# A change to a kernel

A Trainium2 kernel in raw Bass. Each change is traced through the code before it is run; then its result is given, and at the end why.

## The inputs

From the reference program:

~~~python
kernel_name = 'mk_hybrid_d1_jaxref_r8_a42d21'
~~~

The reference program's inputs, by name, type and shape:

~~~text
L0_attn_a_u: float32 [16, 256, 128]
L0_attn_a_W_in: float32 [548, 128]
L0_attn_a_conv_w: float32 [288, 1, 4]
L0_attn_a_conv_b: float32 [288]
L0_attn_a_dt_bias: float32 [4]
L0_attn_a_A_log: float32 [4]
L0_attn_a_D: float32 [4]
L0_attn_a_norm_w: float32 [256]
L0_attn_a_W_out: float32 [128, 256]
L0_attn_b_Win: float32 [512, 128]
L0_attn_b_A_log: float32 [256, 16]
L0_attn_b_WB: float32 [16, 128]
L0_attn_b_WC: float32 [16, 128]
L0_attn_b_Wdt: float32 [256, 128]
L0_attn_b_bdt: float32 [256]
L0_attn_b_dt_bias: float32 [256]
L0_attn_b_gamma: float32 [256]
L0_attn_b_beta: float32 [256]
L0_attn_b_Wout: float32 [128, 256]
L0_ffn_wqkv: float32 [2, 128, 1536]
L0_ffn_q_scale: float32 [2, 64]
L0_ffn_k_scale: float32 [2, 64]
L0_ffn_wo: float32 [2, 512, 128]
L0_ffn_ln_g: float32 [2, 128]
L0_ffn_ln_b: float32 [2, 128]
L0_ffn_w1: float32 [2, 128, 682]
L0_ffn_b1: float32 [2, 682]
L0_ffn_w2: float32 [2, 341, 128]
L0_ffn_b2: float32 [2, 128]
~~~

## The kernel

This version passes the check below. Parts that the changes do not touch are left out, as marked.

~~~python
import numpy as np
import concourse.bass as bass
from concourse import mybir
from contextlib import ExitStack
D, SEQ, BATCH = 128, 256, 16
NT = 2 * SEQ
PAIRS = BATCH // 2
NTOK = BATCH * SEQ
HEADS, DH, WINDOW, DEPTH = 8, 64, 64, 2
INNER = HEADS * DH
HID = 341
HID_TILES = [(0, 128), (128, 128), (256, HID - 256)]
# ... lines 13 to 18 left out
SS_SCALE = 2.0 ** 32
SS_FLOOR = 2.0 ** -63
LN_UNSCALE = 16 * float(np.log(2.0))
NORM_CLIP = 1e12
EPS = 1e-5
def layout(sizes):
    at, out = 0, {}
# ... lines 26 to 35 left out
REST, N_REST = layout(
# ... lines 37 to 40 left out
BF, N_BF = layout([("ident16", 128), ("band", 384), ("causal", 384), ("sel", 32 * 128)])
def program(nc, x_in, first_in, rest_in, bf_in, out):
    f32, bf16 = mybir.dt.float32, mybir.dt.bfloat16
    ACT, ALU, AX = mybir.ActivationFunctionType, mybir.AluOpType, mybir.AxisListType
    ctx = ExitStack()
    with ctx:
        def sb(name, shape, dt=f32):
            return ctx.enter_context(nc.sbuf_tensor(name, shape, dt))
        def sem(name):
            return ctx.enter_context(nc.semaphore(name))
        X = sb("X", [128, NTOK])
# ... lines 52 to 54 left out
        def F(name, a=0, b=None, p=128):
            at, n = FIRST[name]
            return first[0:p, at + a:at + (n if b is None else b)]
        def W(name, a=0, b=None, p0=0, p=128):
            at, n = REST[name]
            return rest[p0:p, at + a:at + (n if b is None else b)]
# ... lines 61 to 66 left out
        def shared(phase, shape):
            at = used.get(phase, 0)
            n = int(np.prod(shape[1:]))
            used[phase] = at + n
            assert used[phase] <= ARENA
            a = arena[0:shape[0], at:at + n]
            if len(shape) == 3:
                a = a.rearrange("p (a b) -> p a b", a=shape[1])
            if len(shape) == 4:
                a = a.rearrange("p (a b c) -> p a b c", a=shape[1], b=shape[2])
            return a
        psum = ctx.enter_context(nc.psum_tensor("psum", [128, 8, 512], f32))
        bank = [psum[:, k, :] for k in range(8)]
        STAT = bank[7]
        XC = sb("XC", [128, NT])
        CEN = sb("CEN", [128, NT])
        LSQ = sb("LSQ", [128, NT])
        LLOG = LRS = LSQ
        CEN2 = sb("CEN2", [128, NT])
        LSQ2 = sb("LSQ2", [128, NT])
# ... lines 87 to 96 left out
            nc.tensor.matmul(STAT, F("mean128"), src, start=True, stop=True).then_inc(ln_mean, 1)
            pe.wait_ge(ln_sq, n + 1)
            nc.tensor.matmul(STAT, F("mean128"), LSQ[:, :], start=True, stop=True).then_inc(ln_var, 1)
# ... lines 100 to 112 left out
        def pair(t):
            return t[:, :].rearrange("p (b t) -> p b t", b=2)
        eps_col = sb("eps_col", [128, 1])
        floor_col = sb("floor_col", [128, 1])
        unscale_col = sb("unscale_col", [128, 1])
# ... lines 118 to 123 left out
        tab = sb("tab", [128, DEPTH, 2, 4, DH])
        b1f = sb("b1f", [128, DEPTH, 6])
# ... lines 126 to 133 left out
        XN = sb("XN", [128, 2, SEQ + CONV - 1])
# ... lines 135 to 144 left out
        Y = shared("ssd", [128, 2, NT])
        YS = shared("ssd", [128, 2, NT])
# ... lines 147 to 165 left out
        a_log = sem("a_log")
        a_rs = sem("a_rs")
        a_yn = sem("a_yn")
# ... lines 169 to 197 stand in the diff
        f_rc = sem("f_rc")
        f_p = sem("f_p")
        f_ptp = sem("f_ptp")
        f_pta = sem("f_pta")
        f_ptd = sem("f_ptd")
        f_pv = sem("f_pv")
        f_oe = sem("f_oe")
        f_at = sem("f_at")
        f_r1 = sem("f_r1")
        f_g = sem("f_g")
        f_ge = sem("f_ge")
        f_a = sem("f_a")
        f_ga = sem("f_ga")
        f_ff = sem("f_ff")
        f_r2 = sem("f_r2")
# ... lines 213 to 221 stand in the diff
        f_sc = sem("f_sc")
        f_prod = sem("f_prod")
        f_rope = sem("f_rope")
# ... lines 225 to 230 stand in the diff
                    sem(f"{tag}_{x}") for x in ("ready", "mean", "cen", "sq", "var", "log", "rs", "out"))
        inner, outer = Norm("fi"), Norm("fo")
        used["mamba"] = used["ssd"]
        XI = shared("mamba", [128, 2, NT])
        SPB = shared("mamba", [128, 4, 2, NT])
        U = shared("mamba", [128, 2, NT])
# ... lines 237 to 272 left out
        m_out = sem("m_out")
        m_x = sem("m_x")
        out_done = sem("out_done")
# ... lines 276 to 310 stand in the diff
            sp_.dma_start(X[:, :], x_in).then_inc(in_x, 16)
            sp_.dma_start(tabs16[:, :], bf_in).then_inc(in_first, 16)
            sp_.dma_start(rest[:, :], rest_in).then_inc(in_rest, 16)
            with sp_.Fori(0, PAIRS) as i:
                sp_.wait_ge(f_x, i + (PAIRS + 1))
                sp_.dma_start(out[:, bass.ds(i * NT, NT)], X[:, bass.ds(i * NT, NT)]).then_inc(out_done, 16)
            sp_.wait_ge(out_done, 16 * PAIRS)
        @block.gpsimd
        def _(pool):
            pool.wait_ge(in_first, 32)
            with pool.Fori(0, PAIRS) as i:
                pool.wait_ge(a_adt, i + 1)
                for q in range(8):
                    b, h = divmod(q, SSD_HEADS)
                    if q >= 2:
                        pool.wait_ge(a_seg, i * 8 + (q - 1))
                    a = adt[:, :].rearrange("p (b t h) -> p b t h", b=2, t=2)[:, b, :, h:h + 1]
                    nc.gpsimd.tensor_tensor(AM[:, q % 2, 0:2, :], F("strict").rearrange("p (t s) -> p t s", t=2),
# ... lines 329 to 349 stand in the diff
                    for hf in range(2):
                        k = 2 * s + hf
                        pool.wait_ge(m_rg, i * 32 + (k + 1))
                        if k == 0:
                            pool.wait_ge(m_u, i + 1)
# ... lines 355 to 360 stand in the diff
            mm = nc.tensor.matmul
            pe.wait_ge(in_first, 32)
            pe.wait_ge(pre_a, 1)
            with pe.Fori(0, PAIRS) as i:
                ln_pe(pe, i + LN_A, XC[:, :])
                pe.wait_ge(ln_out, i + (LN_A + 1))
                for tt in range(4):
                    b, t = divmod(tt, 2)
                    last = mm(bank[5][:, 4 * tt:4 * tt + 4], XN[:, b, 3 + 128 * t:131 + 128 * t],
                              F("a_win", 544, 548), start=True, stop=True)
                last.then_inc(a_dt, 1)
                for k in range(2):
                    for c in range(CONV):
                        last = mm(bank[2 + k][:, :], convW[:, c, 128 * k:128 * k + 128], XN[:, :, c:c + SEQ],
                                  start=c == 0, stop=c == CONV - 1)
                    last.then_inc(a_z, 1)
                for k, dst in ((0, bank[4]), (1, bank[6])):
                    for c in range(CONV):
                        last = mm(dst[0:NS, :], convW[:, c, 256 + NS * k:256 + NS * (k + 1)], XN[:, :, c:c + SEQ],
# ... lines 380 to 420 left out
                for k in range(2):
                    last = mm(STAT, F("mean256"), YS[:, k, :], start=k == 0, stop=k == 1)
                last.then_inc(a_ms, 1)
                pe.wait_ge(a_yn, i * 2 + 2)
                for k in range(2):
                    last = mm(STAT, F("a_wout", 128 * k, 128 * k + 128), Y[:, k, :], start=k == 0, stop=k == 1)
# ... lines 427 to 429 left out
            for l in range(DEPTH):
                for g in range(2):
                    for m, (at, size) in enumerate(HID_TILES):
                        mm(bank[0][0:size, 8 * l + 3 * g + m:8 * l + 3 * g + m + 1],
                           W(f"w1{l}", HID * g + at, HID * g + at + size), W(f"lb{l}"), start=True, stop=True)
            for k in range(2):
                last = mm(bank[0][:, 16:17], W("b_wout", 128 * k, 128 * k + 128), W("b_beta", k, k + 1),
# ... lines 437 to 577 stand in the diff
            with pe.Fori(0, PAIRS) as i:
                ln_pe(pe, i + LN_M, XC[:, :])
                pe.wait_ge(ln_out, i + (LN_M + 1))
                for k in range(2):
                    mm(bank[k][:, :], W("b_wdt", 128 * k, 128 * k + 128), HN[:, :], start=True, stop=True).then_inc(m_pr, 1)
                for k in range(4):
                    mm(bank[2 + k][:, :], W("b_win", 128 * k, 128 * k + 128), HN[:, :], start=True, stop=True).then_inc(m_pr, 1)
# ... lines 585 to 617 left out
        def _(act):
# ... lines 619 to 624 left out
            with act.Fori(0, PAIRS) as i:
# ... lines 626 to 643 left out
                for q in range(8):
# ... lines 645 to 647 left out
                    A(LM[:, q % 2, :], bank[q % 2][:, 0:384], ACT.Exp).then_inc(a_lm, 1)
                for k in range(2):
                    act.wait_ge(a_yg, i * 2 + (k + 1))
                    A(YS[:, k, :], Y[:, k, :], ACT.Square).then_inc(a_ysq, 1)
                act.wait_ge(a_ms, i + 1)
                A(LLOG[:, :], STAT, ACT.Ln, bias=eps_col[:, :]).then_inc(a_log, 1)
# ... lines 654 to 674 stand in the diff
            def inverse_root(norm, wait, variance, root):
                wait(norm.var)
                A(root, variance, ACT.Ln, bias=eps_col[:, :]).then_inc(norm.log, 1)
# ... lines 678 to 743 stand in the diff
            layers_act(0)
            with act.Fori(0, PAIRS) as i:
# ... lines 746 to 789 left out
        def _(dve):
# ... lines 791 to 873 left out
            for k in range(2):
                TS(W("b_wout", 128 * k, 128 * k + 128), W("b_wout", 128 * k, 128 * k + 128), W("b_gamma", k, k + 1),
                   None, ALU.mult)
            TT(dt_bias_b[:, :], W("b_bdt"), W("b_dtb"), ALU.add)
            TS(sg_bias[:, :], W("b_alog"), -1.0, float(np.log(2.0)), ALU.mult, ALU.add)
            TS(th_bias[:, :], W("b_alog"), -0.5, float(0.5 * np.log(2.0)), ALU.mult, ALU.add).then_inc(pre_b, 1)
# ... lines 880 to 909 stand in the diff
            def normalise(norm, wait, centred, root, dst):
# ... lines 911 to 1001 stand in the diff
            dve.wait_ge(f_x, PAIRS)
            with dve.Fori(0, PAIRS) as i:
                xs = X[:, bass.ds(i * NT, NT)]
                v.tensor_copy(XC[:, :], xs).then_inc(ln_in, 1)
                dve.wait_ge(ln_in, i + (LN_M + 1))
                ln_dve(dve, i + LN_M, XC[:, :], pair(HN))
# ... lines 1008 to 1090 left out
    half = np.arange(0, DH, 2, dtype=np.float32)
# ... lines 1092 to 1095 left out
    scale = base[None, :] ** ((t.astype(np.float64) - SEQ // 2) / (WINDOW // 2))[:, None]
    cos, sin = np.cos(freqs), np.sin(freqs)
# ... lines 1098 to 1113 left out
        for part in range(3):
# ... lines 1115 to 1120 left out
    for name, (at, n) in sizes.items():
# ... lines 1122 to 1131 left out
    A = {k[10:]: a for k, a in g.items() if k.startswith("L0_attn_a_")}
# ... lines 1133 to 1145 left out
        w2 = np.zeros((3 * 128, D), np.float32)
# ... lines 1147 to 1166 left out
~~~

## The check

Each version is built for the chip and then run in the instruction-level simulator with its race detector on. The run must end, and the outputs must be finite and agree with the reference within bounds. A version can fail by a data race, a semaphore race, a deadlock, NaN or inf, wrong values, a read of memory that it has not written, or a refusal by the build. The simulator fills memory that was never written with NaN and refuses most reads of bytes that still belong to an earlier tile.

## Change 1, to the kernel above

~~~diff
--- before.py
+++ after.py
@@ -169,29 +169,29 @@
         a_out = sem("a_out")
         a_x = sem("a_x")
         SLOTS = DEPTH * PAIRS
-        R = shared("layers", [128, 2, NT])
+        R = shared("layers", [128, NTOK])
         QKT = [shared("layers", [128, 8, NT]) for _ in range(2)]
         VT = [shared("layers", [128, 4, INNER]) for _ in range(2)]
-        OT = [shared("layers", [128, 4, NT]) for _ in range(2)]
+        OT = shared("layers", [128, 4, NT])
         HA = sb("HA", [128, NT])
         HF = sb("HF", [128, NT])
         HN = sb("HN", [128, NT])
-        SQ = shared("layers", [128, 2, INNER])
+        SQN = shared("layers", [128, 2, INNER])
         CQ = shared("layers", [128, 2, INNER])
-        SQN = shared("layers", [128, 2, INNER])
-        QK = shared("layers", [128, 2, 2 * INNER])
-        SS = sb("SS", [128, 2, 16])
-        SL = sb("SL", [128, 2, 16])
-        SR = sb("SR", [128, 2, 16])
-        SC = sb("SC", [128, 2, 16])
+        SS = sb("SS", [128, 2, HEADS])
+        SL = sb("SL", [128, 2, HEADS])
+        SR = sb("SR", [128, 2, HEADS])
+        SC = sb("SC", [128, 2, HEADS])
         NB = sb("NB", [128, 2, 2])
         LS = sb("LS", [128, 2, 2])
         RC = sb("RC", [128, 2, 2])
         P = sb("P", [128, 2, 384])
         PT = shared("layers", [128, 2, 384])
         GE = shared("layers", [128, 3, NT])
-        S_BANK, P_BANK, O_BANK, D_BANK = (0, 1), (2, 3), 4, (5, 6)
-        qk_bank = psum[:, 5:7, :]
+        S_BANK, P_BANK, O_BANK = (0, 1), 2, 4
+        QK_BANK = (5, 6)
+        V_BANK = bank[3]
+        HID_BANK = ((V_BANK, STAT, V_BANK), (STAT, V_BANK, STAT))
         f_sim = sem("f_sim")
         f_nb = sem("f_nb")
         f_exp = sem("f_exp")
@@ -213,9 +213,7 @@
         f_x = sem("f_x")
         f_h = sem("f_h")
         f_pj = sem("f_pj")
-        f_vp = sem("f_vp")
         f_sq = sem("f_sq")
-        f_v = sem("f_v")
         f_ss = sem("f_ss")
         f_sl = sem("f_sl")
         f_sr = sem("f_sr")
@@ -225,6 +223,8 @@
         f_qk = sem("f_qk")
         f_xp = sem("f_xp")
         f_qkt = sem("f_qkt")
+        f_vp = sem("f_vp")
+        f_v = sem("f_v")
         class Norm:
             def __init__(self, tag):
                 (self.ready, self.mean, self.cen, self.sq, self.var, self.log, self.rs, self.out) = (
@@ -276,35 +276,54 @@
         block = ctx.enter_context(nc.Block())
         LN_A, LN_M = 0, PAIRS
         class Slot:
-            def __init__(self, eng, ph, i, j):
+            def __init__(self, eng, ph, i, j, last=None):
                 self.eng, self.ph, self.i, self.j = eng, ph, i, j
-                self.stream, self.layer = j % 2, j % 4 // 2
+                last = j if last is None else last
+                self.looped = not isinstance(i, int)
+                self.post = 1 <= j and last <= SLOTS
+                self.pre = -1 <= j and last <= SLOTS - 2
+                self.outer = last + 2 < PAIRS
+                self.last = last
+            def has(self, m):
+                return 0 <= self.j + m and self.last + m < SLOTS
+            def side(self, m=0):
+                return (self.j + m) % 2
+            def layer(self, m):
+                assert (self.j + m) // PAIRS == (self.last + m) // PAIRS
+                return (self.j + m) // PAIRS
+            def tokens(self, m):
+                at = (self.j + m) % PAIRS * NT
+                return bass.ds(self.i * (2 * NT) + at, NT) if self.looped else slice(at, at + NT)
             def wait(self, semaphore, per, n, slot=0):
-                const = per * (SLOTS * self.ph + self.j + slot) + n
-                if isinstance(self.i, int):
-                    if 4 * per * self.i + const > 0:
-                        self.eng.wait_ge(semaphore, 4 * per * self.i + const)
+                self.count(semaphore, 2 * per, per * (SLOTS * self.ph + self.j + slot) + n)
+            def wait_pair(self, semaphore, slot):
+                self.count(semaphore, 2, PAIRS * self.ph + (self.j + slot) % PAIRS + 1)
+            def count(self, semaphore, per_turn, const):
+                if not self.looped:
+                    if const > 0:
+                        self.eng.wait_ge(semaphore, const)
                 else:
                     assert const > 0
-                    self.eng.wait_ge(semaphore, self.i * (4 * per) + const)
-            def pair(self, slot):
-                m = self.j + slot
-                return self.i * 2 + (2 * (m // 4) + m % 2)
-            def wait_pair(self, semaphore, slot):
-                m = self.j + slot
-                const = PAIRS * self.ph + 2 * (m // 4) + m % 2 + 1
-                self.eng.wait_ge(semaphore, self.i * 2 + const)
-            def turns(self):
-                return self.j % 4 in (3, 0)
+                    self.eng.wait_ge(semaphore, self.i * per_turn + const)
+            def unit(self, u):
+                m, u = u // 16, u % 16
+                return (m, u) if self.has(m) else None
         def passes(eng, ph, slot):
-            slot(Slot(eng, ph, 0, -1), attention=False, post=False, pre=True)
-            slot(Slot(eng, ph, 0, 0), attention=True, post=False, pre=True)
-            with eng.Fori(0, SLOTS // 4 - 1) as i:
-                for j in range(1, 5):
-                    slot(Slot(eng, ph, i, j), attention=True, post=True, pre=True)
-            for j in range(1, 4):
-                slot(Slot(eng, ph, SLOTS // 4 - 1, j), attention=True, post=True, pre=j < 3)
-            slot(Slot(eng, ph, SLOTS // 4, 0), attention=False, post=True, pre=False)
+            for n in (-2, -1, 0, 1):
+                slot(Slot(eng, ph, 0, n))
+            with eng.Fori(0, 2) as i:
+                for j in (2, 3):
+                    slot(Slot(eng, ph, i, j, j + 2))
+            for n in range(6, PAIRS + 1):
+                slot(Slot(eng, ph, 0, n))
+            with eng.Fori(0, PAIRS // 2 - 1) as i:
+                for j in (PAIRS + 1, PAIRS + 2):
+                    slot(Slot(eng, ph, i, j, j + PAIRS - 4))
+            for n in (SLOTS - 1, SLOTS):
+                slot(Slot(eng, ph, 0, n))
+        START = (1, 4, 8, 11, 15, 18, 22, 25)
+        def item(h, behind):
+            return START.index(h - behind) if h - behind in START else None
         @block.sync
         def _(sp_):
             sp_.dma_start(first[:, :], first_in).then_inc(in_first, 16)
@@ -329,21 +348,25 @@
                                             a.to_broadcast([128, 2, 128]), ALU.mult)
                     nc.gpsimd.tensor_tensor(AM[:, q % 2, 2, :], F("ones"), a[:, 1, :].to_broadcast([128, 128]),
                                             ALU.mult).then_inc(a_am, 1)
-            def pool_slot(k, attention, post, pre):
-                if not pre:
+            def pool_slot(k):
+                if k.outer:
+                    if k.j > -2:
+                        k.wait_pair(outer.cen, 1)
+                    nc.gpsimd.tensor_copy(XC[:, :], X[:, k.tokens(2)]).then_inc(outer.ready, 1)
+                if not k.pre:
                     return
-                for tt in range(4):
-                    k.wait(f_prod, 4, tt + 1, slot=1)
-                    k.wait(f_xp, 4, tt - 1, slot=1)
-                    nc.gpsimd.tensor_tensor(QK[:, tt % 2, :], CQ[:, :, :].rearrange("p a b -> p (a b)"),
-                                            SQN[:, :, :].rearrange("p a b -> p (a b)"), ALU.add).then_inc(f_rope, 1)
-                    k.wait(f_rope, 4, tt + 1, slot=1)
-                    k.wait(f_sc, 4, tt + 1, slot=1)
-                    heads = QK[:, tt % 2, :].rearrange("p (h d) -> p h d", d=DH)
-                    nc.gpsimd.tensor_tensor(heads, heads, SC[:, tt % 2, :].unsqueeze(2).to_broadcast([128, 16, DH]),
+                for n in range(8):
+                    part = n % 2
+                    k.wait(f_prod, 8, n + 1, slot=1)
+                    nc.gpsimd.tensor_tensor(CQ[:, part, :], CQ[:, part, :], SQN[:, part, :], ALU.add).then_inc(f_rope, 1)
+                    k.wait(f_rope, 8, n + 1, slot=1)
+                    k.wait(f_sc, 8, n + 1, slot=1)
+                    heads = CQ[:, part, :].rearrange("p (h d) -> p h d", d=DH)
+                    nc.gpsimd.tensor_tensor(heads, heads, SC[:, part, :].unsqueeze(2).to_broadcast([128, HEADS, DH]),
                                             ALU.mult).then_inc(f_qk, 1)
             def layers_pool(ph):
                 passes(pool, ph, pool_slot)
+            pool.wait_ge(a_x, PAIRS)
             layers_pool(0)
             with pool.Fori(0, PAIRS) as i:
                 for s in range(NS):
@@ -355,6 +378,7 @@
                         if k >= 2:
                             pool.wait_ge(m_vb, i * 32 + (k - 1))
                         nc.gpsimd.tensor_tensor(WU[:, hf, :], RG[:, hf, :], U[:, hf, :], ALU.mult).then_inc(m_wu, 1)
+            pool.wait_ge(m_x, PAIRS)
             layers_pool(1)
         @block.tensor
         def _(pe):
@@ -437,141 +461,143 @@
                           start=k == 0, stop=k == 1)
             last.then_inc(pre_ps, 1)
             pe.wait_ge(pre_b, 1)
-            def scores(k, u):
+            def scores(k, m, u):
                 h, b = u % HEADS, u // HEADS
-                k.wait(f_exp, 16, u - 1)
-                k.wait(f_qkt, 4, 2 * b + 2)
+                k.wait(f_exp, 16, u - 1, slot=m)
+                k.wait(f_qkt, 8, 4 * b + 4, slot=m)
                 s, rows = bank[S_BANK[u % 2]], slice(64 * (h % 2), 64 * (h % 2) + 64)
-                q, key = QKT[k.stream][rows, h // 2, :], QKT[k.stream][rows, 4 + h // 2, :]
+                q, key = QKT[k.side(m)][rows, h // 2, :], QKT[k.side(m)][rows, 4 + h // 2, :]
                 mm(s[:, 0:384], T16("ident16"), T16("band"), start=True, stop=False)
                 mm(s[:, 0:192], q[:, SEQ * b + 128:SEQ * b + 256], key[:, SEQ * b + 64:SEQ * b + 256],
                    start=False, stop=False)
                 mm(s[:, 256:384], q[:, SEQ * b:SEQ * b + 128], key[:, SEQ * b:SEQ * b + 128],
                    start=False, stop=True).then_inc(f_sim, 1)
-            def flip(k, u):
-                k.wait(f_p, 16, u + 1)
-                k.wait(f_ptd if u % 2 else f_pta, 8, u // 2)
+            def flip(k, m, u):
+                k.wait(f_p, 16, u + 1, slot=m)
+                k.wait(f_pta if u % 2 else f_ptd, 8, (u + 1) // 2, slot=m)
                 for c in range(3):
-                    last = nc.tensor.transpose(bank[P_BANK[u % 2]][:, 128 * c:128 * c + 128],
+                    last = nc.tensor.transpose(bank[P_BANK][:, 128 * c:128 * c + 128],
                                                P[:, u % 2, 128 * c:128 * c + 128], F("ident"))
                 last.then_inc(f_ptp, 1)
-            def weigh(k, u):
+            def weigh(k, m, u):
                 h, b = u % HEADS, u // HEADS
-                k.wait(f_ptd if u % 2 else f_pta, 8, u // 2 + 1)
+                k.wait(f_ptd if u % 2 else f_pta, 8, u // 2 + 1, slot=m)
                 if u % 2 == 0:
-                    k.wait(f_oe, 8, u // 2)
+                    k.wait(f_oe, 8, u // 2, slot=m)
                 if h == 0:
-                    k.wait(f_v, 4, 2 * b + 2)
+                    k.wait(f_v, 4, 2 * b + 2, slot=m)
                 o = bank[O_BANK][64 * (h % 2):64 * (h % 2) + 64, :]
-                value = VT[k.stream][:, :, DH * h:DH * h + DH]
+                value = VT[k.side(m)][:, :, DH * h:DH * h + DH]
                 mm(o[:, 128:256], value[:, 2 * b + 1, :], PT[:, u % 2, 128:256], start=True, stop=False)
                 mm(o[:, 128:256], value[:, 2 * b, :], PT[:, u % 2, 0:128], start=False, stop=True)
                 mm(o[:, 0:128], value[:, 2 * b, :], PT[:, u % 2, 256:384], start=True, stop=True).then_inc(f_pv, 1)
-            def out_projection(k):
-                l = (k.j - 1) % 4 // 2
-                k.wait(f_oe, 8, 8, slot=-1)
-                for j in range(4):
-                    last = mm(STAT, W(f"wo{l}", 128 * j, 128 * j + 128), OT[(k.j - 1) % 2][:, j, :],
-                              start=j == 0, stop=j == 3)
-                last.then_inc(f_at, 1)
+            def out_projection(k, half):
+                l = k.layer(-1)
+                if half == 0:
+                    k.wait(f_oe, 8, 8, slot=-1)
+                    if k.outer:
+                        k.wait_pair(outer.log, 2)
+                for j in (2 * half, 2 * half + 1):
+                    last = mm(STAT, W(f"wo{l}", 128 * j, 128 * j + 128), OT[:, j, :], start=j == 0, stop=j == 3)
+                if half:
+                    last.then_inc(f_at, 1)
             def inner_mean(k):
                 k.wait(inner.ready, 1, 1, slot=-1)
                 mm(STAT, F("mean128"), HF[:, :], start=True, stop=True).then_inc(inner.mean, 1)
             def inner_var(k):
                 k.wait(inner.sq, 1, 1, slot=-1)
                 mm(STAT, F("mean128"), LSQ[:, :], start=True, stop=True).then_inc(inner.var, 1)
-            GATE_BANK = (D_BANK[0], D_BANK[1], 7)
-            def gate_half(k, attention, pre):
-                l = (k.j - 1) % 4 // 2
-                k.wait(inner.out, 1, 1, slot=-1)
-                if attention:
-                    k.wait(f_qkt, 4, 4)
-                if pre and k.turns():
-                    k.wait_pair(outer.log, 1)
-                for m, (at, size) in enumerate(HID_TILES):
-                    mm(bank[GATE_BANK[m]][0:size, :], W(f"w1{l}", HID + at, HID + at + size), HN[:, :],
-                       start=True, stop=True).then_inc(f_g, 1)
-            def other_half(k):
-                l = (k.j - 1) % 4 // 2
-                for m, (at, size) in enumerate(HID_TILES):
-                    k.wait(f_ge, 3, m + 1, slot=-1)
-                    mm(bank[GATE_BANK[m]][0:size, :], W(f"w1{l}", at, at + size), HN[:, :],
-                       start=True, stop=True).then_inc(f_a, 1)
+            def hidden(k, half, m, done):
+                at, size = HID_TILES[m]
+                mm(HID_BANK[half][m][0:size, :], W(f"w1{k.layer(-1)}", half * HID + at, half * HID + at + size), HN[:, :],
+                   start=True, stop=True).then_inc(done, 1)
+            def gate_half(k, m):
+                if m == 0:
+                    k.wait(inner.out, 1, 1, slot=-1)
+                elif m == 1:
+                    k.wait(f_v, 4, 3, slot=1)
+                else:
+                    k.wait(f_ge, 3, 1, slot=-1)
+                hidden(k, 1, m, f_g)
+            def other_half(k, m):
+                if m < 2:
+                    k.wait(f_ge, 3, m + 2, slot=-1)
+                else:
+                    k.wait(f_ga, 3, 1, slot=-1)
+                hidden(k, 0, m, f_a)
             def down_projection(k, m):
-                l = (k.j - 1) % 4 // 2
                 size = HID_TILES[m][1]
-                k.wait(f_ga, 3, m + 1, slot=-1)
-                last = mm(bank[D_BANK[0]], W(f"w2{l}", 128 * m, 128 * m + 128, p=size), GE[0:size, m, :],
+                k.wait(f_ga, 3, max(m, 1) + 1, slot=-1)
+                last = mm(STAT, W(f"w2{k.layer(-1)}", 128 * m, 128 * m + 128, p=size), GE[0:size, m, :],
                           start=m == 0, stop=m == 2)
                 if m == 2:
                     last.then_inc(f_ff, 1)
             def outer_mean(k):
-                k.wait_pair(outer.ready, 1)
-                k.wait(f_qkt, 4, 4)
-                mm(bank[D_BANK[0]], F("mean128"), XC[:, :], start=True, stop=True).then_inc(outer.mean, 1)
+                k.wait_pair(outer.ready, 2)
+                k.wait(f_r2, 1, 1, slot=-2)
+                mm(STAT, F("mean128"), XC[:, :], start=True, stop=True).then_inc(outer.mean, 1)
             def outer_var(k):
-                k.wait_pair(outer.sq, 1)
-                mm(bank[D_BANK[0]], F("mean128"), LSQ2[:, :], start=True, stop=True).then_inc(outer.var, 1)
-            def project(k, tt):
-                l = (k.j + 1) % 4 // 2
-                if tt == 0:
+                k.wait_pair(outer.sq, 2)
+                mm(STAT, F("mean128"), LSQ2[:, :], start=True, stop=True).then_inc(outer.var, 1)
+            def project(k, n):
+                tt, part = divmod(n, 2)
+                if n == 0:
                     k.wait(f_h, 1, 1, slot=1)
-                elif tt == 1:
-                    k.wait(f_prod, 4, 1, slot=1)
-                else:
-                    k.wait(f_qkt, 4, tt - 1, slot=1)
-                x = HA[:, 128 * tt:128 * tt + 128]
-                for part in range(2):
-                    last = mm(bank[D_BANK[part]], x, W(f"wqkv{l}", INNER * part, INNER * part + INNER), start=True, stop=True)
-                last.then_inc(f_pj, 1)
+                k.wait(f_qkt, 8, n - 1, slot=1)
+                mm(bank[QK_BANK[part]], HA[:, 128 * tt:128 * tt + 128],
+                   W(f"wqkv{k.layer(1)}", INNER * part, INNER * part + INNER), start=True, stop=True).then_inc(f_pj, 1)
+            def project_v(k, tt):
+                k.wait(f_h, 1, 1, slot=1)
                 k.wait(f_v, 4, tt, slot=1)
-                mm(STAT, x, W(f"wqkv{l}", 2 * INNER, 3 * INNER), start=True, stop=True).then_inc(f_vp, 1)
-            def to_features(k, tt):
-                k.wait(f_qk, 4, tt + 1, slot=1)
-                if tt < 3:
-                    k.wait(f_prod, 4, tt + 2, slot=1)
-                else:
-                    k.wait(f_qkt, 4, 3, slot=1)
-                for c in range(8):
-                    last = nc.tensor.transpose(bank[D_BANK[c // 4]][:, 128 * (c % 4):128 * (c % 4) + 128],
-                                               QK[:, tt % 2, 128 * c:128 * c + 128], F("ident"))
+                if tt == 3 and k.post:
+                    k.wait(f_ga, 3, 3, slot=-1)
+                mm(V_BANK, HA[:, 128 * tt:128 * tt + 128], W(f"wqkv{k.layer(1)}", 2 * INNER, 3 * INNER),
+                   start=True, stop=True).then_inc(f_vp, 1)
+            def to_features(k, n):
+                part = n % 2
+                k.wait(f_qk, 8, n + 1, slot=1)
+                for c in range(4):
+                    last = nc.tensor.transpose(bank[QK_BANK[part]][:, 128 * c:128 * c + 128],
+                                               CQ[:, part, 128 * c:128 * c + 128], F("ident"))
                 last.then_inc(f_xp, 1)
-            def pe_dense(k, h, attention, post, pre):
-                if h == 0 and post:
-                    out_projection(k)
-                elif h == 1 and pre and k.turns():
+            def pe_dense(k, h):
+                if k.outer and h == 1:
                     outer_mean(k)
-                elif h == 3 and post:
-                    inner_mean(k)
-                elif h == 5 and pre and k.turns():
+                if k.outer and h == 4:
                     outer_var(k)
-                elif h == 6 and post:
-                    inner_var(k)
-                elif h == 9 and post:
-                    gate_half(k, attention, pre)
-                elif h == 12 and post:
-                    other_half(k)
-                elif h in (14, 15, 16) and post:
-                    down_projection(k, h - 14)
-                elif h in (19, 21, 25, 28) and pre:
-                    project(k, (19, 21, 25, 28).index(h))
-                elif h in (23, 26, 30, 31) and pre:
-                    to_features(k, (23, 26, 30, 31).index(h))
-            def pe_slot(k, attention, post, pre):
-                if attention:
-                    scores(k, 0)
-                    scores(k, 1)
+                if k.post:
+                    if h in (5, 6):
+                        out_projection(k, h - 5)
+                    elif h == 9:
+                        inner_mean(k)
+                    elif h == 13:
+                        inner_var(k)
+                    elif h == 17:
+                        gate_half(k, 0)
+                        gate_half(k, 1)
+                    elif h == 18:
+                        gate_half(k, 2)
+                    elif h in (19, 20, 22):
+                        other_half(k, (19, 20, 22).index(h))
+                    elif h in (23, 24, 25):
+                        down_projection(k, h - 23)
+                if k.pre:
+                    if item(h, 5) is not None:
+                        to_features(k, item(h, 5))
+                    if item(h, 0) is not None:
+                        project(k, item(h, 0))
+                    if h in (2, 8, 14, 27):
+                        project_v(k, (2, 8, 14, 27).index(h))
+            def pe_slot(k):
                 for u in range(16):
-                    if attention and u < 14:
-                        scores(k, u + 2)
-                    pe_dense(k, 2 * u, attention, post, pre)
-                    if attention:
-                        flip(k, u)
-                    pe_dense(k, 2 * u + 1, attention, post, pre)
-                    if attention and u >= 1:
-                        weigh(k, u - 1)
-                if attention:
-                    weigh(k, 15)
+                    if k.unit(u + 2):
+                        scores(k, *k.unit(u + 2))
+                    pe_dense(k, 2 * u)
+                    if k.unit(u):
+                        flip(k, *k.unit(u))
+                    pe_dense(k, 2 * u + 1)
+                    if k.unit(u - 1):
+                        weigh(k, *k.unit(u - 1))
             def layers_pe(ph):
                 passes(pe, ph, pe_slot)
             layers_pe(0)
@@ -654,21 +680,23 @@
                 act.wait_ge(a_log, i + 1)
                 A(LRS[:, :], LLOG[:, :], ACT.Exp, scale=-0.5).then_inc(a_rs, 1)
             act.wait_ge(pre_b, 1)
-            def exponentials(k, u):
-                k.wait(f_nb, 16, u + 1)
-                k.wait(f_ptp, 16, u - 1)
+            def exponentials(k, m, u):
+                k.wait(f_nb, 16, u + 1, slot=m)
+                k.wait(f_ptp, 16, u - 1, slot=m)
                 s = bank[S_BANK[u % 2]]
                 A(P[:, u % 2, 64:256], s[:, 0:192], ACT.Exp, bias=NB[:, u % 2, 0:1], accum_out=LS[:, u % 2, 0:1])
                 A(P[:, u % 2, 256:384], s[:, 256:384], ACT.Exp, bias=NB[:, u % 2, 1:2],
                   accum_out=LS[:, u % 2, 1:2]).then_inc(f_exp, 1)
-            def flipped_act(k, u):
-                k.wait(f_ptp, 16, u + 1)
-                k.wait(f_pv, 16, u - 1)
-                A(PT[:, 0, :], bank[P_BANK[0]][:, 0:384], ACT.Copy).then_inc(f_pta, 1)
-            def output(k, n):
-                b, j = divmod(n, 4)
-                k.wait(f_pv, 16, 2 * n + 2)
-                A(OT[k.stream][:, j, SEQ * b:SEQ * b + SEQ], bank[O_BANK][:, 0:256], ACT.Copy).then_inc(f_oe, 1)
+            def flipped_act(k, m, u):
+                k.wait(f_ptp, 16, u + 1, slot=m)
+                k.wait(f_pv, 16, u - 1, slot=m)
+                A(PT[:, 0, :], bank[P_BANK][:, 0:384], ACT.Copy).then_inc(f_pta, 1)
+            def output(k, m, u):
+                b, j = divmod(u // 2, 4)
+                k.wait(f_pv, 16, u + 2, slot=m)
+                if u == 0:
+                    k.wait(f_at, 1, 1, slot=m - 1)
+                A(OT[:, j, SEQ * b:SEQ * b + SEQ], bank[O_BANK][:, 0:256], ACT.Copy).then_inc(f_oe, 1)
             def square_centred(norm, wait, centred, square):
                 wait(norm.cen)
                 A(square, centred, ACT.Square).then_inc(norm.sq, 1)
@@ -678,66 +706,62 @@
                 wait(norm.log)
                 A(root, root, ACT.Exp, scale=-0.5).then_inc(norm.rs, 1)
             def gelus(k):
-                l = (k.j - 1) % 4 // 2
                 for m, (at, size) in enumerate(HID_TILES):
                     k.wait(f_g, 3, m + 1, slot=-1)
-                    A(GE[0:size, m, :], bank[(D_BANK[0], D_BANK[1], 7)[m]][0:size, :], ACT.Gelu,
-                      bias=b1f[0:size, l, 3 + m:4 + m]).then_inc(f_ge, 1)
+                    A(GE[0:size, m, :], HID_BANK[1][m][0:size, :], ACT.Gelu,
+                      bias=b1f[0:size, k.layer(-1), 3 + m:4 + m]).then_inc(f_ge, 1)
                 nc.scalar.preload_act_table_set(EXP_LN)
-            def squares(k, tt):
-                k.wait(f_pj, 4, tt + 1, slot=1)
-                k.wait(f_ss, 4, tt, slot=1)
-                A(SQ[:, :, :], qk_bank, ACT.Square).then_inc(f_sq, 1)
+            def squares(k, n):
+                k.wait(f_pj, 8, n + 1, slot=1)
+                k.wait(f_rope, 8, n - 1, slot=1)
+                A(SQN[:, n % 2, :], bank[QK_BANK[n % 2]], ACT.Square).then_inc(f_sq, 1)
             def values(k, tt):
                 k.wait(f_vp, 4, tt + 1, slot=1)
-                A(VT[(k.j + 1) % 2][:, tt, :], STAT, ACT.Copy).then_inc(f_v, 1)
-            def norms(k, tt):
-                k.wait(f_ss, 4, tt + 1, slot=1)
-                A(SL[:, tt % 2, :], SS[:, tt % 2, :], ACT.Ln, bias=floor_col[:, :], scale=SS_SCALE).then_inc(f_sl, 1)
-                k.wait(f_sl, 4, tt + 1, slot=1)
-                A(SR[:, tt % 2, :], SL[:, tt % 2, :], ACT.Exp, bias=unscale_col[:, :], scale=-0.5).then_inc(f_sr, 1)
-            def features(k, tt):
-                k.wait(f_xp, 4, tt + 1, slot=1)
-                A(QKT[(k.j + 1) % 2][:, :, 128 * tt:128 * tt + 128], qk_bank.rearrange("p a (c t) -> p (a c) t", t=128),
-                  ACT.Copy).then_inc(f_qkt, 1)
-            def act_dense(k, h, post, pre):
+                A(VT[k.side(1)][:, tt, :], V_BANK, ACT.Copy).then_inc(f_v, 1)
+            def norms(k, n):
+                k.wait(f_ss, 8, n + 1, slot=1)
+                A(SL[:, n % 2, :], SS[:, n % 2, :], ACT.Ln, bias=floor_col[:, :], scale=SS_SCALE).then_inc(f_sl, 1)
+                k.wait(f_sl, 8, n + 1, slot=1)
+                A(SR[:, n % 2, :], SL[:, n % 2, :], ACT.Exp, bias=unscale_col[:, :], scale=-0.5).then_inc(f_sr, 1)
+            def features(k, n):
+                tt, part = divmod(n, 2)
+                k.wait(f_xp, 8, n + 1, slot=1)
+                A(QKT[k.side(1)][:, 4 * part:4 * part + 4, 128 * tt:128 * tt + 128],
+                  bank[QK_BANK[part]].rearrange("p (c t) -> p c t", t=128), ACT.Copy).then_inc(f_qkt, 1)
+            def act_dense(k, h):
                 def inner_at(semaphore):
                     k.wait(semaphore, 1, 1, slot=-1)
                 def outer_at(semaphore):
-                    k.wait_pair(semaphore, 1)
-                if h == 3 and pre and k.turns():
+                    k.wait_pair(semaphore, 2)
+                if k.outer and h == 3:
                     square_centred(outer, outer_at, CEN2[:, :], LSQ2[:, :])
-                elif h == 5 and post:
+                if k.outer and h == 5:
+                    inverse_root(outer, outer_at, STAT, LSQ2[:, :])
+                if k.post and h == 12:
                     square_centred(inner, inner_at, CEN[:, :], LSQ[:, :])
-                elif h == 7 and post:
+                if k.post and h == 14:
                     inverse_root(inner, inner_at, STAT, LSQ[:, :])
-                elif h == 10 and post:
+                if k.post and h == 18:
                     gelus(k)
-                if h == 6 and pre and k.turns():
-                    inverse_root(outer, outer_at, bank[D_BANK[0]], LSQ2[:, :])
-                if h in (20, 22, 26, 29) and pre:
-                    squares(k, (20, 22, 26, 29).index(h))
-                    values(k, (20, 22, 26, 29).index(h))
-                if h in (21, 23, 27, 30) and pre:
-                    norms(k, (21, 23, 27, 30).index(h))
-                if h in (24, 27, 31) and pre:
-                    features(k, (24, 27, 31).index(h))
-                if h == 31 and pre:
-                    features(k, 3)
-            def act_slot(k, attention, post, pre):
-                if attention:
-                    exponentials(k, 0)
+                if k.pre:
+                    if item(h, 1) is not None:
+                        squares(k, item(h, 1))
+                    if item(h, 3) is not None:
+                        norms(k, item(h, 3))
+                    if item(h, 6) is not None:
+                        features(k, item(h, 6))
+                    if h in (3, 9, 15, 28):
+                        values(k, (3, 9, 15, 28).index(h))
+            def act_slot(k):
                 for u in range(16):
-                    if attention and u < 15:
-                        exponentials(k, u + 1)
-                    if attention and u % 2 and u >= 3:
-                        output(k, (u - 3) // 2)
-                    act_dense(k, 2 * u, post, pre)
-                    if attention and u % 2 == 0:
-                        flipped_act(k, u)
-                    act_dense(k, 2 * u + 1, post, pre)
-                if attention:
-                    output(k, 7)
+                    if k.unit(u + 1):
+                        exponentials(k, *k.unit(u + 1))
+                    if u % 2 and k.unit(u - 3):
+                        output(k, *k.unit(u - 3))
+                    act_dense(k, 2 * u)
+                    if u % 2 == 0 and k.unit(u):
+                        flipped_act(k, *k.unit(u))
+                    act_dense(k, 2 * u + 1)
             def layers_act(ph):
                 nc.scalar.preload_act_table_set(EXP_LN)
                 passes(act, ph, act_slot)
@@ -880,30 +904,30 @@
             dve.wait_ge(pre_b, 1)
             dve.wait_ge(a_x, PAIRS)
             def shifted(src, dst, done):
-                v.tensor_copy(dst[0:64, :], src[0:64, :])
-                v.tensor_copy(dst[64:128, :].rearrange("p (b t) -> p b t", b=2)[:, :, 1:],
-                              src[64:128, :].rearrange("p (b t) -> p b t", b=2)[:, :, 0:SEQ - 1]).then_inc(done, 1)
-            def maxima(k, u):
-                k.wait(f_sim, 16, u + 1)
-                k.wait(f_exp, 16, u - 1)
+                TS(dst[0:64, :], src[0:64, :], 1.0, None, ALU.mult)
+                TS(dst[64:128, :].rearrange("p (b t) -> p b t", b=2)[:, :, 1:],
+                   src[64:128, :].rearrange("p (b t) -> p b t", b=2)[:, :, 0:SEQ - 1], 1.0, None, ALU.mult).then_inc(done, 1)
+            def maxima(k, m, u):
+                k.wait(f_sim, 16, u + 1, slot=m)
+                k.wait(f_exp, 16, u - 1, slot=m)
                 v.reduce_max(NB[:, u % 2, :], bank[S_BANK[u % 2]][:, 0:384].rearrange("p (k s) -> p k s", k=2), AX.X,
                              negate=True).then_inc(f_nb, 1)
-            def probabilities(k, u):
-                k.wait(f_exp, 16, u + 1)
+            def probabilities(k, m, u):
+                k.wait(f_exp, 16, u + 1, slot=m)
                 v.reciprocal(RC[:, u % 2, :], LS[:, u % 2, :]).then_inc(f_rc, 1)
-                k.wait(f_rc, 16, u + 1)
+                k.wait(f_rc, 16, u + 1, slot=m)
                 TS(P[:, u % 2, 64:256], P[:, u % 2, 64:256], RC[:, u % 2, 0:1], None, ALU.mult)
                 TS(P[:, u % 2, 256:384], P[:, u % 2, 256:384], RC[:, u % 2, 1:2], None, ALU.mult).then_inc(f_p, 1)
-            def flipped_dve(k, u):
-                k.wait(f_ptp, 16, u + 1)
-                k.wait(f_pv, 16, u - 1)
-                v.tensor_copy(PT[:, 1, :], bank[P_BANK[1]][:, 0:384]).then_inc(f_ptd, 1)
+            def flipped_dve(k, m, u):
+                k.wait(f_ptp, 16, u + 1, slot=m)
+                k.wait(f_pv, 16, u - 1, slot=m)
+                v.tensor_copy(PT[:, 1, :], bank[P_BANK][:, 0:384]).then_inc(f_ptd, 1)
             def after_attention(k):
-                s = (k.j - 1) % 2
+                r = R[:, k.tokens(-1)]
                 k.wait(f_at, 1, 1, slot=-1)
-                TT(R[:, s, :], R[:, s, :], STAT, ALU.add).then_inc(f_r1, 1)
+                TT(r, r, STAT, ALU.add).then_inc(f_r1, 1)
                 k.wait(f_r1, 1, 1, slot=-1)
-                shifted(R[:, s, :], HF, inner.ready)
+                shifted(r, HF, inner.ready)
             def centre(norm, wait, src, mean, dst):
                 wait(norm.mean)
                 TT(dst, src, mean, ALU.subtract).then_inc(norm.cen, 1)
@@ -911,91 +935,87 @@
                 wait(norm.rs)
                 wait(norm.cen)
                 TT(dst, centred, root, ALU.mult).then_inc(norm.out, 1)
-            def gated(k):
-                l = (k.j - 1) % 4 // 2
-                for m, (at, size) in enumerate(HID_TILES):
-                    k.wait(f_a, 3, m + 1, slot=-1)
-                    STT(GE[0:size, m, :], bank[(D_BANK[0], D_BANK[1], 7)[m]][0:size, :], b1f[0:size, l, m:m + 1],
-                        GE[0:size, m, :], ALU.add, ALU.mult).then_inc(f_ga, 1)
-            def after_feed_forward(k, pre):
-                s, l = (k.j - 1) % 2, (k.j - 1) % 4 // 2
+            def gated(k, m):
+                size = HID_TILES[m][1]
+                k.wait(f_a, 3, m + 1, slot=-1)
+                STT(GE[0:size, m, :], HID_BANK[0][m][0:size, :], b1f[0:size, k.layer(-1), m:m + 1],
+                    GE[0:size, m, :], ALU.add, ALU.mult).then_inc(f_ga, 1)
+            def after_feed_forward(k):
+                r = R[:, k.tokens(-1)]
                 k.wait(f_ff, 1, 1, slot=-1)
-                STT(R[:, s, :], bank[D_BANK[0]], W(f"b2{l}"), R[:, s, :], ALU.add, ALU.add).then_inc(f_r2, 1)
-                k.wait(f_r2, 1, 1, slot=-1)
-                if l == DEPTH - 1:
-                    xs = X[:, bass.ds(k.pair(-1) * NT, NT)]
-                    TT(xs, xs, R[:, s, :], ALU.add).then_inc(f_x, 1)
-                elif pre:
-                    shifted(R[:, s, :], HA, f_h)
-            def next_pair(k):
-                v.tensor_copy(XC[:, :], X[:, bass.ds(k.pair(1) * NT, NT)]).then_inc(outer.ready, 1)
-            def begin_pair(k, post):
-                s = (k.j + 1) % 2
-                if post:
-                    k.wait_pair(f_x, -1)
-                normalise(outer, lambda x: k.wait_pair(x, 1), CEN2[:, :], LSQ2[:, :], R[:, s, :])
-                k.wait_pair(outer.out, 1)
-                shifted(R[:, s, :], HA, f_h)
-            def products(k, tt):
-                l = (k.j + 1) % 4 // 2
-                k.wait(f_sq, 4, tt + 1, slot=1)
-                k.wait(f_rope, 4, tt, slot=1)
-                x = qk_bank.rearrange("p a (h r d) -> p a h r d", h=HEADS, r=2)
-                cos = tab[:, l, tt % 2, 0:2, :].unsqueeze(2).to_broadcast([128, 2, HEADS, DH])
-                TT(CQ[:, :, :].rearrange("p a (h d) -> p a h d", h=HEADS), qk_bank.rearrange("p a (h d) -> p a h d", h=HEADS),
-                   cos, ALU.mult)
-                y = SQN[:, :, :].rearrange("p a (h r d) -> p a h r d", h=HEADS, r=2)
+                STT(r, STAT, W(f"b2{k.layer(-1)}"), r, ALU.add, ALU.add).then_inc(f_r2, 1)
+                if k.layer(-1) == DEPTH - 1:
+                    k.wait(f_r2, 1, 1, slot=-1)
+                    xs = X[:, k.tokens(-1)]
+                    TT(xs, xs, r, ALU.add).then_inc(f_x, 1)
+            def begin_slot(k):
+                if k.layer(1):
+                    k.wait(f_r2, 1, 1, slot=1 - PAIRS)
+                else:
+                    k.wait_pair(outer.out, 1)
+                k.wait(f_pj, 8, 8)
+                k.wait(f_vp, 4, 4)
+                shifted(R[:, k.tokens(1)], HA, f_h)
+            def products(k, n):
+                tt, part = divmod(n, 2)
+                k.wait(f_sq, 8, n + 1, slot=1)
+                k.wait(f_ss, 8, n + 1, slot=1)
+                k.wait(f_xp, 8, n - 1, slot=1)
+                x = bank[QK_BANK[part]].rearrange("p (h r d) -> p h r d", h=HEADS, r=2)
+                t = tab[:, k.layer(1), tt % 2, :, :]
+                TT(CQ[:, part, :].rearrange("p (h d) -> p h d", h=HEADS), bank[QK_BANK[part]].rearrange("p (h d) -> p h d", h=HEADS),
+                   t[:, part, :].unsqueeze(1).to_broadcast([128, HEADS, DH]), ALU.mult)
+                y = SQN[:, part, :].rearrange("p (h r d) -> p h r d", h=HEADS, r=2)
                 for r in range(2):
-                    sin = tab[:, l, tt % 2, 2:4, 32 * r:32 * r + 32].unsqueeze(2).to_broadcast([128, 2, HEADS, 32])
-                    last = TT(y[:, :, :, r, :], x[:, :, :, 1 - r, :], sin, ALU.mult)
+                    sin = t[:, 2 + part, 32 * r:32 * r + 32].unsqueeze(1).to_broadcast([128, HEADS, 32])
+                    last = TT(y[:, :, r, :], x[:, :, 1 - r, :], sin, ALU.mult)
                 last.then_inc(f_prod, 1)
-            def sums(k, tt):
-                k.wait(f_sq, 4, tt + 1, slot=1)
-                v.reduce_sum(SS[:, tt % 2, :], SQ[:, :, :].rearrange("p a (h d) -> p (a h) d", d=DH), AX.X).then_inc(f_ss, 1)
-            def clipped(k, tt):
-                k.wait(f_sr, 4, tt + 1, slot=1)
-                k.wait(f_qk, 4, tt - 1, slot=1)
-                TS(SC[:, tt % 2, :], SR[:, tt % 2, :], NORM_CLIP, None, ALU.min).then_inc(f_sc, 1)
-            def dve_dense(k, h, post, pre):
+            def sums(k, n):
+                k.wait(f_sq, 8, n + 1, slot=1)
+                k.wait(f_sl, 8, n - 1, slot=1)
+                v.reduce_sum(SS[:, n % 2, :], SQN[:, n % 2, :].rearrange("p (h d) -> p h d", d=DH), AX.X).then_inc(f_ss, 1)
+            def clipped(k, n):
+                k.wait(f_sr, 8, n + 1, slot=1)
+                k.wait(f_qk, 8, n - 1, slot=1)
+                TS(SC[:, n % 2, :], SR[:, n % 2, :], NORM_CLIP, None, ALU.min).then_inc(f_sc, 1)
+            def dve_dense(k, h):
                 def inner_at(semaphore):
                     k.wait(semaphore, 1, 1, slot=-1)
                 def outer_at(semaphore):
-                    k.wait_pair(semaphore, 1)
-                if h == 0 and pre and k.turns():
-                    next_pair(k)
-                elif h == 1 and post:
-                    after_attention(k)
-                elif h == 4 and post:
-                    centre(inner, inner_at, HF[:, :], STAT, CEN[:, :])
-                elif h == 8 and post:
-                    normalise(inner, inner_at, CEN[:, :], LSQ[:, :], HN[:, :])
-                elif h == 13 and post:
-                    gated(k)
-                elif h == 17 and post:
-                    after_feed_forward(k, pre)
-                if h == 2 and pre and k.turns():
-                    centre(outer, outer_at, XC[:, :], bank[D_BANK[0]], CEN2[:, :])
-                if h == 18 and pre and k.turns():
-                    begin_pair(k, post)
-                if h in (20, 22, 26, 29) and pre:
-                    sums(k, (20, 22, 26, 29).index(h))
-                    products(k, (20, 22, 26, 29).index(h))
-                if h in (21, 23, 27, 30) and pre:
-                    clipped(k, (21, 23, 27, 30).index(h))
-            def dve_slot(k, attention, post, pre):
-                if attention:
-                    maxima(k, 0)
-                    maxima(k, 1)
-                    probabilities(k, 0)
+                    k.wait_pair(semaphore, 2)
+                if k.pre and h == 0:
+                    begin_slot(k)
+                if k.outer and h == 2:
+                    centre(outer, outer_at, XC[:, :], STAT, CEN2[:, :])
+                if k.outer and h == 7:
+                    normalise(outer, outer_at, CEN2[:, :], LSQ2[:, :], R[:, k.tokens(2)])
+                if k.post:
+                    if h == 7:
+                        after_attention(k)
+                    elif h == 11:
+                        centre(inner, inner_at, HF[:, :], STAT, CEN[:, :])
+                    elif h == 16:
+                        normalise(inner, inner_at, CEN[:, :], LSQ[:, :], HN[:, :])
+                    elif h in (21, 22, 23):
+                        gated(k, h - 21)
+                    elif h == 27:
+                        after_feed_forward(k)
+                if k.pre:
+                    if item(h, 2) is not None:
+                        sums(k, item(h, 2))
+                        products(k, item(h, 2))
+                    if item(h, 4) is not None:
+                        clipped(k, item(h, 4))
+            def dve_slot(k):
                 for u in range(16):
-                    if attention and u < 14:
-                        maxima(k, u + 2)
-                    dve_dense(k, 2 * u, post, pre)
-                    if attention and u < 15:
-                        probabilities(k, u + 1)
-                    dve_dense(k, 2 * u + 1, post, pre)
-                    if attention and u % 2:
-                        flipped_dve(k, u)
+                    if k.unit(u + 2):
+                        maxima(k, *k.unit(u + 2))
+                    dve_dense(k, 2 * u)
+                    if k.unit(u + 1):
+                        probabilities(k, *k.unit(u + 1))
+                    dve_dense(k, 2 * u + 1)
+                    if u % 2 and k.unit(u):
+                        flipped_dve(k, *k.unit(u))
             def layers_dve(ph):
                 passes(dve, ph, dve_slot)
             layers_dve(0)
~~~

### Trace

1. The diff, hunk by hunk.
- Buffers: `R` becomes `[128, NTOK]`. `OT` becomes one buffer. `SQ` and `QK` go. `SS`, `SL`, `SR`, `SC` shrink to `HEADS`. `P_BANK` is bank 2, `QK_BANK` is banks 5 and 6, `V_BANK` is bank 3. `HID_BANK` alternates bank 3 and `STAT` (bank 7).
- Semaphores: `f_vp` and `f_v` are declared further down.
- `Slot` and `passes`: slots -2..16, with new flags `post`, `pre`, `outer`, helpers `has`, `tokens`, `layer`, `unit`, and the table `START`.
- Pool: copies `X` into `XC`; rope sums and scaling in place in `CQ`, eight items a slot; waits on `a_x` and `m_x`.
- PE: attention units run across slot borders; the dense work is re-timed; V goes through bank 3.
- ACT and DVE: matching changes, per-item `f_pj`, `f_sq`, `f_qkt`.

2. Slot cover. `PAIRS` = 8, `SLOTS` = 16. The list -2,-1,0,1 is followed by `Fori(0, 2)` with j = 2,3 (slots 2..5), then 6,7,8, then `Fori(0, 3)` with j = 9,10 (slots 9..14), then 15,16. Each slot occurs once. `self.post = 1 <= j and last <= SLOTS` gives 1..16; `self.pre` gives -1..14; `self.outer` gives -2..5. The assert in `layer` holds: j = 2, last 4 gives 0 for m = ±1; j = 10, last 14 gives 11 and 15, both layer 1. Loop waits step by `2 * per`, matching two slots a turn.

3. Space. The listed "layers" shapes sum to 4096 + 8192 + 4096 + 2048 + 1024 + 1024 + 768 + 1536 = 22784 elements, against 24832 before. The arena assert is no danger.

4. `XC` is now written by Pool. Could the copy overtake a reader? For j > -2 it waits `outer.cen` of pair j+1, and that subtraction waited for `outer.mean`, so both PE and DVE have finished reading. At j = -2 Pool has waited `a_x` or `m_x` to `PAIRS`. Operands are SBUF only, so Pool may access them. Nothing wrong here.

5. `STAT` as one shared bank. `outer_mean` waits `f_r2` at slot -2, the previous slot's last `STAT` read. `out_projection` in an outer slot waits `outer.log`. In slots 6 and up that wait is absent: is the earlier `after_feed_forward` read finished? `f_oe` 8 needs `weigh` of unit 15, which needs `flipped_dve(15)`, issued on DVE after h = 27 of the slot before. The Trainium skill's TensorE page calls VectorE's queue strict FIFO, so that later completion follows the read. The next users wait `inner.ready`, `inner.sq`, `inner.out` in turn, each after the read of the bank. The order holds.

6. `P_BANK` is one bank. `flip(u)` odd waits `f_pta` at (u+1)//2, even waits `f_ptd` at u//2, thus the evacuation of unit u-1. For u = 1 that is `f_pta` 1, for u = 2 `f_ptd` 1. `OT` single: `output(0)` waits `f_at` of slot m-1, incremented by PE at h = 6 before `weigh(2)` needs `f_oe`. No cycle there.

7. QK chain. `squares(n)` waits `f_rope` n-1, so item n-2 has been read from `SQN`; `products` waits `f_ss` n+1 before overwriting it and `f_xp` n-1 before overwriting `CQ`; Pool waits `f_prod` and `f_sc`; `project(n)` waits `f_qkt` n-1. Each counter receives 8 per slot. Slot -1, n = 0 yields constants of -1 or 0 in non-looped slots, which `count` skips. Consistent.

8. `V_BANK` sharing. In slot j, `values` tt = 0..2 run at h = 3, 9, 15, the gate and hidden matmuls use bank 3 from h = 17, and `project_v` tt = 3 at h = 27 waits `f_ga` 3 under `k.post`. The gate side is:
`elif m == 1:` / `k.wait(f_v, 4, 3, slot=1)`.
First trip, slot 1: 4·(0+1+1)+3 = 11. `values` for slots 0 and 1 gave 8, slot 2's first three give 11 by h = 15. Met. Slot 14: 4·15+3 = 63. Slots 0..14 gave 60 and slot 15's three give 63, since slot 14 has `pre`. Met.

9. What happens on that line at slot 15, where `post` is true and `pre` is false? The constant is 4·(0+15+1)+3 = 67. Who increments `f_v`? Only `A(VT[k.side(1)][:, tt, :], V_BANK, ACT.Copy).then_inc(f_v, 1)`, called inside `if k.pre:` of `act_dense`, with h in (3, 9, 15, 28). `pre` covers j = -1..14, that is sixteen slots of four: 64 in total in phase 0. No other printed line increments `f_v`, and the call `gate_half(k, 1)` stands under `if k.post:` with no test of `pre`.

10. Can a later increment satisfy it? Phase 1's values come from ACT after it leaves phase 0. ACT at slot 15, h = 18 runs `gelus`, which waits `f_g` for m = 1: 3·(15-1)+2 = 44. PE has given 42 through slot 14 plus one for `gate_half(k, 0)`, so 43, and is itself stopped before m = 1. ACT stops too, DVE stops in `gated` or an attention wait, and the sync engine waits for `f_x` values from phase 1. Phase 1's `project_v` is behind the stopped PE stream. So 67 is unreachable.

11. Does anything stop the run sooner? The hidden-layer order: gate 2 waits `f_ge` 1, other 0 `f_ge` 2, other 1 `f_ge` 3, other 2 `f_ga` 1, down `f_ga` 2, 2, 3; PE h = 17, 18, 19, 20, 22, 23..25 against DVE h = 21, 22, 23 interlocks without a cycle. `VT` side j+1 is rewritten only after `project_v` at h = 2, behind `weigh(15)` of slot j-1 on PE, and matmuls complete in order. `begin_slot` waits `f_pj` 8 and `f_vp` 4 before `HA` is rewritten; for layer 1 it waits `f_r2` at slot 1-`PAIRS`, giving 1 at j = 7. Nothing earlier fails.

12. Weighing: the changed buffers and banks are ordered by their waits, and no operand looks illegal. The wait `f_v` ≥ 67 in slot 15 of the first phase exceeds the 64 increments that can occur, on every schedule. The forecast is that PE halts there, ACT and DVE follow, and the run ends in a deadlock.

Verdict before the run: it deadlocks (chance of passing: 3 in 100).

### Result

The version failed with a data race.

~~~text
PsumBankConflict: PSUM bank conflict (core 0): Activation READ(psum) and the earlier PE WRITE(psum) both use PSUM bank 7, partitions 0-31, and nothing orders them: the earlier instruction is PE instruction #785 and engine Activation is only synchronized with PE instructions through #784.
Prior Instruction I-1514 :  PE Matmult wait:S[fo_ready]>=2 out=[dt.float32@psum_set+3584:[[4096, 128], [1, 512]]] in=[dt.float32@XC_set:[[512, 128], [1, 512]], dt.float32@first_set+128:[[2892, 128], [1, 128]]] start_tensor_calc=True stop_tensor_calc=True tile_size=(128, 128) tile_position=(0, 0)  update:S[fo_mean]++1
Current Instruction I-9207 : ACT Activation wait:S[fo_var]>=1 out=[dt.float32@LSQ2_set:[[512, 128], [1, 512]]] in=[dt.float32@psum_set+3584:[[4096, 128], [1, 512]], dt.float32@eps_col_set:[[1, 128], [1, 1]], 1, 0] func=ActivationFunctionType.Ln  update:S[fo_log]++1
~~~

## Trying a fix

The message sets the Activation read of bank 7 that follows `fo_var` ≥ 1 against the PE matmul that waits `fo_ready` ≥ 2. These are `inverse_root` for the first outer pair and `outer_mean` for the second. Pool raises `fo_ready` to 2 after `fo_cen` 1, which precedes the variance, and the added `k.wait(f_r2, 1, 1, slot=-2)` is skipped in slots -1, 0 and 1. So PE may overwrite `STAT` before ACT reads it. `outer_mean` has to wait for the preceding pair's `outer.log`; a wait there covers every outer slot, while `out_projection` starts only in slot 1. Slot -2 has no preceding pair. Steps 9 and 10 also found a hidden fault: `gate_half` wants `f_v` 67 in slot 15, against 64. Slot 15 still needs 64 to protect bank 3, and slot 16 needs no further count.

~~~diff
--- before.py
+++ after.py
@@ -516,5 +516,8 @@
                     k.wait(inner.out, 1, 1, slot=-1)
                 elif m == 1:
-                    k.wait(f_v, 4, 3, slot=1)
+                    if k.pre:
+                        k.wait(f_v, 4, 3, slot=1)
+                    elif k.has(0):
+                        k.wait(f_v, 4, 4)
                 else:
                     k.wait(f_ge, 3, 1, slot=-1)
@@ -536,4 +539,6 @@
                 k.wait_pair(outer.ready, 2)
                 k.wait(f_r2, 1, 1, slot=-2)
+                if k.j > -2:
+                    k.wait_pair(outer.log, 1)
                 mm(STAT, F("mean128"), XC[:, :], start=True, stop=True).then_inc(outer.mean, 1)
             def outer_var(k):
~~~

Slot j now waits for the `outer.log` count of pair j+1, raised in slot j-1, so the next mean follows the variance read. ACT needs only work of earlier slots, the earlier `outer_var` among it, so no cycle arises. Slot 15 waits for `f_v` 64, which slot 14 supplies, and slot 16 inherits that order on PE. The main risk is another unordered access or a late deadlock that the early stop hid; the other printed counts appear consistent. Chance of passing: 80 in 100.

The patched version passed the check.

The run confirms both waits together; neither was tested alone, and no chip ran it. The patch cures the race, and the `f_v` 67 wait is gone. Corrections: "skipped in slots -1, 0 and 1. So PE may overwrite": in 0 and 1, `f_qkt` already orders PE after the Ln. "Slot 15 still needs 64": `flip(1)` waits on slot 15's `f_pta`, which follows 64 on ACT. The surplus waits give up no overlap.

## Why change 1 failed

The PSUM page of the Trainium skill decides it: a TensorE write meeting a ScalarE read in one bank and quadrant raises `PSUM_COLLISION` and mostly spoils the read. Without overlap, a mean with `start=True` landing first replaces the variance. A chip is exposed too (not run). Before the change `outer_mean` used bank 5 and waited `k.wait(f_qkt, 4, 4)`, which in slot 0 followed the Ln on ACT.

The trace in hindsight. Step 5 went wrong. It took `outer_mean` as guarded by `f_r2`, "the previous slot's last `STAT` read", without evaluating the constant for the first slots: in slot -1 of the first phase it is -1 - 2 + 1 = -2, and `count` emits nothing. In the second phase it asks 14, already passed.

Slots 0 and 1 are covered without it: PE has by then waited on `f_qkt` from `features`, which ACT issues after its Ln. Slot -2 has no such work, since `pre` starts at -1, so the mean of slot -1 is the exposed one.

Step 4 had the deciding fact, Pool's wait on `outer.cen`, but asked only about `XC`. The "Nothing earlier fails" of step 11 and the "ordered by their waits" of step 12 fall with it.

The deadlock of steps 9 and 10 recounts correctly, 67 against 64, but comes later and no run shows it.

To carry over. When a pipeline's accumulator moves to a shared PSUM bank, evaluate each guarding wait in the prologue slots of every phase, where a helper may drop it or its count may already have passed, and check that some remaining order puts the write after the bank's last reader, not only after an earlier one.
